# A change to a kernel

A Trainium2 kernel in raw Bass. Each change is traced through the code before it is run; then its result is given, and at the end why.

## The inputs

From the reference program:

~~~python
kernel_name = 'mk_flamingo_gated_d1_seqx_r8_ab9dc0'
~~~

The reference program's inputs, by name, type and shape:

~~~text
x: float32 [64, 64, 128]
ctx_1024: float32 [64, 64, 128]
g_xattn: float32 [1]
g_ffn: float32 [1]
L0_xattn_Wq: float32 [128, 128]
L0_xattn_bq: float32 [128]
L0_xattn_Wk: float32 [128, 128]
L0_xattn_bk: float32 [128]
L0_xattn_Wv: float32 [128, 128]
L0_xattn_bv: float32 [128]
L0_xattn_Wo: float32 [128, 128]
L0_xattn_bo: float32 [128]
L0_ffn_sg: float32 [352, 128]
L0_ffn_su: float32 [352, 128]
L0_ffn_sd: float32 [128, 352]
L0_ffn_rg: float32 [7, 352, 128]
L0_ffn_ru: float32 [7, 352, 128]
L0_ffn_rd: float32 [7, 128, 352]
L0_ffn_wr: float32 [7, 128]
L0_ffn_rb: float32 [7]
~~~

## The kernel

This version passes the check below. Parts that the changes do not touch are left out, as marked.

~~~python
from contextlib import ExitStack
import concourse.bass as bass
from concourse import mybir
F32 = mybir.dt.float32
F32R = mybir.dt.float32r
BF16 = mybir.dt.bfloat16
ALU = mybir.AluOpType
ACT = mybir.ActivationFunctionType
AX = mybir.AxisListType
P = 128
D = 128
B, L = 64, 64
H, DK = 16, 8
U = L // 2
I = 352
E = 8
GB = 8
NG = B // GB
GT = GB * L
NT = GT // P
CH = [(0, 128), (128, 128), (256, 96)]
NC_ = len(CH)
NS = E * NC_
HS = 5
VW = DK + 1
SCORES_AT = {6 + 3 * (b // 2) + b % 2: b for b in range(GB)}
TRANSPOSE_AT = {n + 1: b for n, b in SCORES_AT.items()}
CONTEXT_AT = {9 + 3 * m: m for m in range(NT)}
NORMALISE_AT = {n + 1: m for n, m in CONTEXT_AT.items()}
PROJECT_AT = {n + 2: m for n, m in CONTEXT_AT.items()}
QEXP_AT = {n - 3: b for n, b in SCORES_AT.items()}
BIG = 1e30
EPS = 1e-5
SCALE = float(DK) ** -0.5
def gated_block(nc, x, ctxT, gates, wq, bq, wk, bk, wv, bv, wo, bo, wgu, wd, wrT, rb, out):
    st = ExitStack()
    with st:
        def sb(name, shape, dt=F32):
            return st.enter_context(nc.sbuf_tensor(name, shape, dt))
        def sem(name):
            return st.enter_context(nc.semaphore(name))
        bank = [st.enter_context(nc.psum_tensor(f"bank{i}", [P, 512], F32)) for i in range(8)]
        ident = sb("ident", [P, P])
        quadpick = sb("quadpick", [P, GB, 4, L], BF16)
        picked = sb("picked", [P, GB, 4])
        quadmask = sb("quadmask", [P, 4])
        headsum = sb("headsum", [P, GB, P])
        rowmask = sb("rowmask", [P, 4])
        halfmask = sb("halfmask", [P, 2])
        pick16 = sb("pick16", [16, E, P], F32R)
# ... lines 51 to 53 left out
        bqk = sb("bqk", [P, 2])
# ... lines 55 to 63 left out
        GUW = E * 2 * I
        gu_hi = sb("gu_hi", [P, GUW], F32R)
        gu_lo = sb("gu_lo", [P, GUW], F32R)
        wd_hi = sb("wd_hi", [P, NC_, E * D], F32R)
        wd_lo = sb("wd_lo", [P, NC_, E * D], F32R)
# ... lines 69 to 83 left out
        qsq = xnT
# ... lines 85 to 89 left out
        bias = sb("bias", [P, L])
        seld = sb("seld", [P, 2, L])
        selP = sb("selP", [P, NT, H])
        vblk = sb("vblk", [P, GB * 8, 2, VW])
        mx = sb("mx", [P, 2, 8])
        prob = sb("prob", [P, 2, 8, L])
        pick16f = prob[0:16].rearrange("p s a k -> p (s a k)").rearrange("p (e n) -> p e n", e=E)
        probT = sb("probT", [P, 2, 512])
        vtmp = probT[:, 0].rearrange("p (b d) -> p b d", b=4)
# ... lines 99 to 105 left out
        lg = sb("lg", [P, NT, 7])
        lt = sb("lt", [P, NT, 7])
        oh1 = sb("oh1", [P, NT, 7])
        oh2 = sb("oh2", [P, NT, 7])
        rs = sb("rs", [P, 8, NT])
        W = sb("W", [P, NT, 8])
        W16 = sb("W16", [P, NT, 16])
        whi = sb("whi", [P, NT, 8], F32R)
        WT = sb("WT", [16, GT], F32R)
        work = sb("work", [P, 7168])
        wB = work[:, 0:1024].rearrange("p (s t) -> p s t", s=2)
        acc = work[:, 1024:1536]
        yw = work[:, 1536:2048]
        fin = work[:, 2048:2560].rearrange("p (m d) -> p m d", m=NT)
        x2keep = work[:, 2560:3072].rearrange("p (m d) -> p m d", m=NT)
        tg = work[:, 4096:5120].rearrange("p (s t) -> p s t", s=2)
        ag = work[:, 5120:6144].rearrange("p (s t) -> p s t", s=2)
        hg = work[:, 6144:7168].rearrange("p (s t) -> p s t", s=2)
        h_hi = sb("h_hi", [P, HS, GT], F32R)
        h_lo = sb("h_lo", [P, HS, GT], F32R)
        small_in = sem("small_in")
        wqkv_in = sem("wqkv_in")
        wgt_a_in = sem("wgt_a_in")
        wgt_b_in = sem("wgt_b_in")
        wgt_c_in = sem("wgt_c_in")
        wgt_c2_in = sem("wgt_c2_in")
        c_ident = sem("c_ident")
        c_gp = sem("c_gp")
        c_masks = sem("c_masks")
        c_zero = sem("c_zero")
        c_pick = sem("c_pick")
        rowmask_ok = sem("rowmask_ok")
        pick_ok = sem("pick_ok")
        tgate_ok = sem("tgate_ok")
        tbo_ok = sem("tbo_ok")
        wr_ok = sem("wr_ok")
        wgt_hi = sem("wgt_hi")
        wgt_lo = sem("wgt_lo")
        wgt_c_hi = sem("wgt_c_hi")
        wgt_c_lo = sem("wgt_c_lo")
        x_in = sem("x_in")
        ctx_in = sem("ctx_in")
        out_done = sem("out_done")
# ... lines 149 to 160 left out
        qsq_ok = sem("qsq_ok")
# ... lines 162 to 170 left out
        vtmp_ok = sem("vtmp_ok")
        vblk_ok = sem("vblk_ok")
# ... lines 173 to 195 left out
        lg_ok = sem("lg_ok")
        rt_ok = sem("rt_ok")
        dif_ok = sem("dif_ok")
        edif_ok = sem("edif_ok")
        w_ok = sem("w_ok")
# ... lines 201 to 211 left out
        lo_ok = sem("lo_ok")
# ... lines 213 to 218 left out
        arrived = sem("arrived")
# ... lines 220 to 223 left out
        def meet(eng):
            eng.drain().then_inc(arrived, 1)
            eng.wait_ge(go[eng.engine], 1)
            eng.sem_inc(go[eng.engine], -1)
        def meet_pool(gp):
            gp.drain()
            gp.wait_ge(arrived, 4)
            gp.sem_inc(arrived, -4)
            gp.sem_clear(counted)
            for sem_ in go.values():
                gp.sem_inc(sem_, 1)
        x_v = x.rearrange("(t p) d -> p t d", p=P)
        out_v = out.rearrange("(t p) d -> p t d", p=P)
        @block.sync
        def _(sp):
# ... lines 239 to 261 left out
            for dst, src in ((bqk[:, 0:1], bq.unsqueeze(1)), (bqk[:, 1:2], bk.unsqueeze(1)),
# ... lines 263 to 265 left out
                             (rb_b[:], rb.unsqueeze(0).broadcast_to([P, 7])),
                             (gate_in[:], gates.unsqueeze(0).broadcast_to([P, 2]))):
                sp.dma_start(dst, src).then_inc(small_in, 16)
            half = GUW // 2
            sp.dma_start(work[:, 0:half], wgu[:, 0:half]).then_inc(wgt_a_in, 16)
            sp.dma_start(work[:, half:GUW], wgu[:, half:GUW]).then_inc(wgt_b_in, 16)
            sp.dma_start(work[0:96, GUW:GUW + E * D].rearrange("p (e h) -> p e h", e=E),
                         wd[:, 256:352, :].rearrange("e i h -> i e h")).then_inc(wgt_c2_in, 16)
            next_group(1)
            sp.wait_ge(wgt_hi, 1)
            sp.wait_ge(wgt_lo, 1)
            for c in range(2):
                sp.dma_start(work[:, c * E * D:(c + 1) * E * D].rearrange("p (e h) -> p e h", e=E),
                             wd[:, c * P:(c + 1) * P, :].rearrange("e i h -> i e h")).then_inc(wgt_c_in, 16)
            sp.wait_ge(x_in, 32)
            sp.wait_ge(ctx_in, 64)
            meet(sp)
# ... lines 283 to 299 left out
        def _(gp):
# ... lines 301 to 317 left out
            gp.affine_select(out=pick16f, in_=pick16f, compare_op=ALU.not_equal, fill=1.0, base=-E,
                             pattern=[[-1, E], [0, P]], channel_multiplier=1).then_inc(c_pick, 1)
            def expand_queries(b):
                gp.tensor_tensor(
                    qexp[:, b], q[:, b * L:(b + 1) * L].unsqueeze(1).broadcast_to([P, 4, L]),
                    rowmask[:].unsqueeze(2).broadcast_to([P, 4, L]), ALU.mult).then_inc(qexp_ok, 1)
            def spread_values(hv):
                gp.wait_ge(vtmp_ok, hv + 1)
                for px in range(2):
                    src = vtmp.rearrange("p b (j x c d) -> p (b j) x c d", j=4, x=2, c=2)[:, :, px]
                    dst = vblk[:, hv * 32:hv * 32 + 32, px, 0:DK].rearrange("p (n c) d -> p n c d", c=2)
                    gp.tensor_scalar(dst, src, halfmask[:, px:px + 1], None, ALU.mult).then_inc(vblk_ok, 1)
            def attend(n):
                if n == 0:
                    gp.wait_ge(var_ok, 1)
                    gp.tensor_tensor(rstd[:], ve[:], negh[:], ALU.pow).then_inc(rstd_ok, 1)
                if n == 1:
                    gp.wait_ge(tbo_ok, 1)
                    gp.tensor_tensor(xpb[:], xg[:], tbo[:].unsqueeze(1).broadcast_to([P, NT, D]),
                                     ALU.add).then_inc(xpb_ok, 1)
                if n == 2:
                    gp.wait_ge(q_ok, 1)
                    gp.tensor_tensor(qsq[:], q[:], q[:], ALU.mult).then_inc(qsq_ok, 1)
                    gp.wait_ge(rowmask_ok, 1)
                    gp.wait_ge(c_zero, 8)
                if n in QEXP_AT:
                    expand_queries(QEXP_AT[n])
                if n == 5:
                    spread_values(0)
                if n == 7:
                    spread_values(1)
                if n == 21:
                    gp.wait_ge(var2_ok, 1)
                    gp.tensor_tensor(rstd2[:], ve2[:], negh[:], ALU.pow).then_inc(rstd2_ok, 1)
            def weights_lo():
                half = GUW // 2
                for k in range(2):
                    gp.wait_ge(wgt_hi, k + 1)
                    gp.tensor_tensor(gu_lo[:, k * half:(k + 1) * half], work[:, k * half:(k + 1) * half],
                                     gu_hi[:, k * half:(k + 1) * half].bitcast(F32),
                                     ALU.subtract).then_inc(wgt_lo, 1)
                gp.wait_ge(wgt_c_hi, 1)
                gp.tensor_tensor(wd_lo[0:96, 2], work[0:96, GUW:GUW + E * D], wd_hi[0:96, 2].bitcast(F32),
                                 ALU.subtract).then_inc(wgt_c_lo, 1)
                for c in range(2):
                    gp.wait_ge(wgt_c_hi, c + 2)
                    gp.tensor_tensor(wd_lo[:, c], work[:, c * E * D:(c + 1) * E * D],
                                     wd_hi[:, c].bitcast(F32), ALU.subtract).then_inc(wgt_c_lo, 1)
            def lo_part(n):
                w = CH[n % 3][1]
                gp.wait_ge(hi_ok, n + 1)
                gp.tensor_tensor(h_lo[0:w, n % HS], hg[0:w, n % 2], h_hi[0:w, n % HS].bitcast(F32),
                                 ALU.subtract).then_inc(lo_ok, 1)
            def add_expert(e):
                gp.wait_ge(yw_ok, e + 1)
                if e == 0:
                    gp.tensor_copy(acc, yw).then_inc(acc_ok, 1)
                else:
                    gp.wait_ge(acc_ok, e)
                    gp.tensor_tensor(acc, acc, yw, ALU.add).then_inc(acc_ok, 1)
            def iteration(experts, attention):
                for n in range(NS):
                    if attention and n == 0:
                        attend(0)
                    if experts and n >= 1:
                        lo_part(n - 1)
                    if experts and n % 3 == 2 and n >= 5:
                        add_expert((n - 5) // 3)
                    if attention and n > 0:
                        attend(n)
                if experts:
                    lo_part(NS - 1)
                    add_expert(E - 1)
            iteration(False, True)
            weights_lo()
            meet_pool(gp)
            iteration(True, True)
            meet_pool(gp)
# ... lines 396 to 400 left out
        def _(act):
            act.wait_ge(small_in, 16 * 7)
            act.activation(tgate[:], gate_in[:], ACT.Tanh).then_inc(tgate_ok, 1)
            def weights_hi():
                half = GUW // 2
                for k, arrived in enumerate((wgt_a_in, wgt_b_in)):
                    act.wait_ge(arrived, 16)
                    act.copy(gu_hi[:, k * half:(k + 1) * half],
                             work[:, k * half:(k + 1) * half]).then_inc(wgt_hi, 1)
                act.wait_ge(wgt_c2_in, 16)
                act.copy(wd_hi[0:96, 2], work[0:96, GUW:GUW + E * D]).then_inc(wgt_c_hi, 1)
                act.wait_ge(wgt_c_in, 32)
                for c in range(2):
                    act.copy(wd_hi[:, c], work[:, c * E * D:(c + 1) * E * D]).then_inc(wgt_c_hi, 1)
            def probT_copy(b):
                act.wait_ge(pT_ps, b + 1)
                if b == 0:
                    act.wait_ge(vblk_ok, 4)
                if b >= 2:
                    act.wait_ge(pv_ps, b - 1)
                act.copy(probT[:, b % 2], bank[6][:]).then_inc(pT_ok, 1)
# ... lines 422 to 426 left out
            def round_h(n):
                w = CH[n % 3][1]
                act.wait_ge(h_ok, n + 1)
                if n >= HS:
                    act.wait_ge(y_ps, (n - HS) // 3 + 1)
                act.copy(h_hi[0:w, n % HS], hg[0:w, n % 2]).then_inc(hi_ok, 1)
# ... lines 433 to 438 left out
            def weight_copy(e):
                act.wait_ge(wB_ps, e + 1)
                act.copy(wB[:, e % 2], bank[4][:]).then_inc(wB_ok, 1)
            def attend(n):
                if n == 1:
                    act.wait_ge(xnT_ps, 1)
                    act.copy(xnT[:], bank[5][:]).then_inc(xnT_ok, 1)
                if n == 2:
                    act.wait_ge(q_ps, 1)
                    act.activation(q[:], bank[6][:], ACT.Identity, bias=bqk[:, 0:1]).then_inc(q_ok, 1)
                    act.wait_ge(c_zero, 1)
                    for j in range(4):
                        r = slice(32 * j, 32 * j + 32)
                        act.activation(kquad[r, j], bank[7][r, :], ACT.Identity,
                                       bias=bqk[r, 1:2]).then_inc(k_ok, 1)
            def exponentials(b):
                act.wait_ge(sub_ok, b + 1)
                act.activation(prob[:, b % 2], prob[:, b % 2], ACT.Exp, scale=SCALE).then_inc(exp_ok, 1)
            def iteration(experts, attention):
                for n in range(NS):
# ... lines 459 to 466 left out
                    if experts:
                        if n >= 1:
                            round_h(n - 1)
                        if n == 2:
                            act.wait_ge(wT_ps, 1)
                            act.copy(WT[:], bank[4][0:16, :]).then_inc(wT_ok, 1)
                        if n == 1:
                            act.wait_ge(dif_ok, 1)
                            act.activation(rs[:, 3], rs[:, 2], ACT.Exp).then_inc(edif_ok, 1)
                        if n % 3 == 0 and n >= 3:
                            weight_copy(n // 3 - 1)
                    if attention:
                        attend(n)
                if experts:
                    weight_copy(E - 1)
                    round_h(NS - 1)
                if attention:
                    act.wait_ge(xn2T_ps, 1)
                    if experts:
                        act.wait_ge(u_ps, NS)
                    act.copy(xhi[:], bank[6][:]).then_inc(xhi_ok, 1)
            iteration(False, True)
            weights_hi()
            meet(act)
            iteration(True, True)
            meet(act)
# ... lines 493 to 497 left out
        def _(dve):
# ... lines 499 to 502 left out
            dve.wait_ge(c_zero, 4)
            dve.memset(halfmask[0:64, 0:1], 1.0).then_inc(c_zero, 1)
            dve.memset(halfmask[64:128, 1:2], 1.0).then_inc(c_zero, 1)
            dve.memset(vblk[0:64, :, 0, DK:VW], 1.0).then_inc(c_zero, 1)
            dve.memset(vblk[64:128, :, 1, DK:VW], 1.0).then_inc(c_zero, 1)
            dve.wait_ge(c_ident, 1)
            dve.tensor_reduce(picked[:], ident[:].rearrange("p (b j r) -> p b r j", b=GB, j=4), AX.X,
                              ALU.add).then_inc(c_zero, 1)
            dve.tensor_reduce(quadmask[:], ident[:].rearrange("p (b j r) -> p j b r", b=GB, j=4), AX.XY,
                              ALU.add).then_inc(c_zero, 1)
            dve.wait_ge(c_zero, 10)
            dve.tensor_copy(quadpick[:], picked[:].unsqueeze(3).broadcast_to([P, GB, 4, L])).then_inc(c_zero, 1)
            dve.wait_ge(c_masks, 1)
            dve.tensor_reduce(rowmask[:], headsum[:, 0, 0:H].rearrange("p (j r) -> p r j", r=4), AX.X,
                              ALU.add).then_inc(rowmask_ok, 1)
            dve.wait_ge(c_pick, 1)
            dve.tensor_copy(pick16[:], pick16f).then_inc(pick_ok, 1)
            def first_norm():
                for m in range(NT):
                    i = dve.bn_stats(stats[:, m], xg[:, m])
                i.then_inc(bn_ok, 1)
                dve.wait_ge(bn_ok, 1)
                for m in range(NT):
                    i = dve.bn_aggr(mv[:, m], stats[:, m])
                i.then_inc(mv_ok, 1)
                dve.wait_ge(mv_ok, 1)
                dve.tensor_scalar(ve[:], mv[:, :, 1], EPS, None, ALU.add).then_inc(var_ok, 1)
                dve.wait_ge(rstd_ok, 1)
                for m in range(NT):
                    i = dve.tensor_scalar(xn[:, m], xg[:, m], mv[:, m, 0:1], rstd[:, m:m + 1],
                                          ALU.subtract, ALU.mult)
                i.then_inc(xn_ok, 1)
# ... lines 535 to 605 left out
            def second_norm():
                dve.wait_ge(rstd2_ok, 1)
                for m in range(NT):
                    i = dve.tensor_scalar(xn2[:, m], x2[:, m], mv2[:, m, 0:1], rstd2[:, m:m + 1],
                                          ALU.subtract, ALU.mult)
                i.then_inc(xn2_ok, 1)
            def take_logits():
                dve.tensor_tensor(lg[:], bank[7][:, 0:NT * 8].rearrange("p (m e) -> p m e", e=8)[:, :, 0:7],
                                  rb_b[:].unsqueeze(1).broadcast_to([P, NT, 7]), ALU.add).then_inc(lg_ok, 1)
            def top2():
                k = [0]
                def step(ins):
                    k[0] += 1
                    ins.then_inc(rt_ok, 1)
                    dve.wait_ge(rt_ok, k[0])
                b7 = lambda a: a.unsqueeze(2).broadcast_to([P, NT, 7])
                first = firstof[:].unsqueeze(1).broadcast_to([P, NT, 7])
                m1, m2, dif, edif, den, w1, w2, v = (rs[:, i] for i in range(8))
                dve.wait_ge(lg_ok, 1)
                for top, pick in ((m1, oh1), (m2, oh2)):
                    step(dve.tensor_reduce(top, lg[:], AX.X, ALU.max))
                    step(dve.tensor_tensor(lt[:], lg[:], b7(top), ALU.is_equal))
                    step(dve.tensor_tensor(lt[:], lt[:], first, ALU.mult))
                    step(dve.tensor_reduce(v, lt[:], AX.X, ALU.max))
                    step(dve.tensor_tensor(pick[:], lt[:], b7(v), ALU.is_equal))
                    if pick is oh1:
                        dve.scalar_tensor_tensor(lg[:], oh1[:], -BIG, lg[:], ALU.mult, ALU.add).then_inc(w_ok, 1)
                        dve.wait_ge(w_ok, 1)
                dve.tensor_tensor(dif, m2, m1, ALU.subtract).then_inc(dif_ok, 1)
                dve.wait_ge(edif_ok, 1)
                dve.tensor_scalar(den, edif, 1.0, 2.0, ALU.add, ALU.mult).then_inc(w_ok, 1)
                dve.wait_ge(w_ok, 2)
                dve.reciprocal(w1, den).then_inc(w_ok, 1)
                dve.wait_ge(w_ok, 3)
                dve.tensor_tensor(w2, edif, w1, ALU.mult).then_inc(w_ok, 1)
                dve.tensor_tensor(oh1[:], oh1[:], b7(w1), ALU.mult).then_inc(w_ok, 1)
                dve.wait_ge(w_ok, 5)
                dve.tensor_tensor(oh2[:], oh2[:], b7(w2), ALU.mult).then_inc(w_ok, 1)
                dve.wait_ge(w_ok, 6)
                dve.tensor_tensor(W[:, :, 1:8], oh1[:], oh2[:], ALU.add).then_inc(w_ok, 1)
                dve.wait_ge(w_ok, 7)
                dve.tensor_copy(whi[:], W[:]).then_inc(w_ok, 1)
                dve.wait_ge(w_ok, 8)
                dve.tensor_copy(W16[:, :, 0:8], whi[:].bitcast(F32))
                dve.tensor_tensor(W16[:, :, 8:16], W[:], whi[:].bitcast(F32), ALU.subtract).then_inc(var_w, 1)
            def weigh(e):
                dve.wait_ge(y_ps, e + 1)
                dve.wait_ge(wB_ok, e + 1)
                if e >= 1:
                    dve.wait_ge(acc_ok, e)
                dve.tensor_tensor(yw, bank[4][:], wB[:, e % 2], ALU.mult).then_inc(yw_ok, 1)
# ... lines 657 to 674 left out
            def attend(n):
                if n == 3:
                    choose()
                if n == 4:
                    value_bias(0)
                if n == 5:
                    query_mask()
                if n == 6:
                    value_bias(1)
                if n in SCORES_AT:
                    softmax_shift(SCORES_AT[n])
                if n in PROJECT_AT:
                    residual(PROJECT_AT[n])
                if n == 20:
                    second_var()
                if n == 21:
                    second_norm()
            def iteration(experts, attention, finishing):
                if experts:
                    take_logits()
                for n in range(NS):
                    if attention and n == 0:
                        first_norm()
                    if attention and n in NORMALISE_AT:
                        normalise(NORMALISE_AT[n])
                    if experts:
                        hidden(n)
                        if n == 0:
                            if finishing:
                                finish(1)
                                dve.wait_ge(fin_ok, 1)
                            dve.tensor_copy(x2keep, x2[:]).then_inc(keep_ok, 1)
                            top2()
                        if n % 3 == 2 and n >= 5:
                            weigh((n - 5) // 3)
                    if attention:
                        attend(n)
                if attention:
                    dve.wait_ge(xhi_ok, 1)
                    dve.tensor_tensor(xlo[:], bank[6][:], xhi[:].bitcast(F32), ALU.subtract).then_inc(xlo_ok, 1)
                if experts:
                    weigh(E - 1)
            once()
            dve.wait_ge(x_in, 16)
            iteration(False, True, False)
# ... lines 720 to 728 left out
        def _(pe):
            def values(hv):
                if hv:
                    pe.wait_ge(vtmp_ok, 1)
                else:
                    pe.wait_ge(k_ok, 4)
                for b in range(4):
                    i = pe.matmul(bank[7][:, b * D:(b + 1) * D],
                                  ctx[:, hv * 4 + b].rearrange("p a l -> p (a l)"), wv_sb[:],
                                  start=True, stop=True)
                i.then_inc(v_ps, 1)
# ... lines 740 to 753 left out
            def prob_transposes(b):
                pe.wait_ge(exp_ok, b + 1)
                if b == 0:
                    pe.wait_ge(selP_ok, 2)
                else:
                    pe.wait_ge(pT_ok, b)
                for j in range(4):
                    i = pe.transpose(bank[6][:, j * P:(j + 1) * P],
                                     prob[:, b % 2, 2 * j:2 * j + 2].rearrange("p a k -> p (a k)"), ident[:])
                i.then_inc(pT_ps, 1)
            def context(b):
                pe.wait_ge(pT_ok, b + 1)
                pe.wait_ge(vblk_ok, 2 * (b // 4) + 2)
                if b == 0:
                    pe.wait_ge(vtmp_ok, 2)
                elif b % 2 == 0:
                    pe.wait_ge(x2_ok, b // 2)
                r = slice(64 * (b % 2), 64 * (b % 2) + 64)
                for n in range(8):
                    i = pe.matmul(bank[7][r, n * 2 * VW:(n + 1) * 2 * VW], probT[:, b % 2, n * 64:(n + 1) * 64],
                                  vblk[:, b * 8 + n].rearrange("p x v -> p (x v)"), start=True, stop=True)
                i.then_inc(pv_ps, 1)
# ... lines 776 to 781 left out
            def second_transposes():
                pe.wait_ge(xn2_ok, 1)
                pe.wait_ge(pT_ok, GB)
                for m in range(NT):
                    i = pe.transpose(bank[6][:, m * P:(m + 1) * P], xn2[:, m], ident[:])
                i.then_inc(xn2T_ps, 1)
# ... lines 788 to 799 left out
            def spread_weight(e):
                if e == 0:
                    pe.wait_ge(wT_ok, 1)
                else:
                    pe.wait_ge(yw_ok, e)
                pe.matmul(bank[4][:], pick16[:, e], WT[:], start=True, stop=True).then_inc(wB_ps, 1)
# ... lines 806 to 812 left out
                    for k, (wt, xx) in enumerate(((gu_hi, xhi), (gu_hi, xlo), (gu_lo, xhi))):
                        i = pe.matmul(bank[bk_][0:w, :], wt[:, o:o + w], xx[:], start=k == 0, stop=k == 2)
                    i.then_inc(sem_, 1)
            def down(e):
                pe.wait_ge(lo_ok, 3 * e + 3)
                pe.wait_ge(wB_ok, e + 1)
                for c in range(3):
                    w = CH[c][1]
                    sl = (3 * e + c) % HS
                    for k, (wt, hh) in enumerate(((wd_hi, h_hi), (wd_hi, h_lo), (wd_lo, h_hi))):
                        i = pe.matmul(bank[4][:], wt[0:w, c, e * D:(e + 1) * D], hh[0:w, sl],
                                      start=c == 0 and k == 0, stop=c == 2 and k == 2)
                i.then_inc(y_ps, 1)
# ... lines 826 to 831 left out
            def attend(n):
# ... lines 833 to 848 left out
                if n == 5:
                    pe.wait_ge(seld_ok, 1)
                    pe.transpose(bank[6][:, 0:P], seld[:].rearrange("p a l -> p (a l)"),
                                 ident[:]).then_inc(selT_ps, 1)
                    values(1)
                if n in SCORES_AT:
                    scores(SCORES_AT[n])
                if n in TRANSPOSE_AT:
                    prob_transposes(TRANSPOSE_AT[n])
                if n in CONTEXT_AT:
                    context(2 * CONTEXT_AT[n])
                    context(2 * CONTEXT_AT[n] + 1)
                if n in NORMALISE_AT:
                    ctx_transpose(NORMALISE_AT[n])
                if n in PROJECT_AT:
                    project(PROJECT_AT[n])
            def iteration(experts, attention, finishing):
                for n in range(NS):
                    if experts:
                        gate_up(n)
                        if n == 0 and finishing:
                            sum_transposes(1)
                        if n == 2:
                            if finishing:
                                pe.wait_ge(fin_ok, 1)
                            weight_transposes()
                        if n % 3 == 0 and n >= 3:
                            spread_weight(n // 3 - 1)
                        if n % 3 == 1 and n >= 4:
                            down((n - 4) // 3)
                    if attention:
                        if experts and n == 1:
                            pe.wait_ge(lg_ok, 1)
                        attend(n)
                if attention:
                    second_transposes()
                if experts:
                    spread_weight(E - 1)
                    down(E - 1)
                if attention:
                    logits()
            pe.wait_ge(c_ident, 1)
            pe.wait_ge(c_masks, 1)
            pe.wait_ge(c_zero, 11)
            pe.wait_ge(wqkv_in, 64)
            pe.wait_ge(ctx_in, 32)
            pe.wait_ge(wr_ok, 2)
            iteration(False, True, False)
            meet(pe)
            pe.wait_ge(pick_ok, 1)
            pe.wait_ge(wgt_lo, 2)
            pe.wait_ge(wgt_c_lo, 3)
            iteration(True, True, False)
            meet(pe)
            with pe.Fori(2, NG):
# ... lines 904 to 908 left out
def kernel(**inputs):
# ... lines 910 to 917 left out
    down = np.concatenate([a["L0_ffn_sd"][None], a["L0_ffn_rd"]])
# ... lines 919 to 930 left out
    args = [nc.dram_tensor(f"in_{k}", v.shape, _mybir.dt.from_np(v.dtype), kind="ExternalInput").ap()
            for k, v in arrays.items()]
    y = nc.dram_tensor("out_y", (B * L, D), _mybir.dt.float32, kind="ExternalOutput").ap()
# ... lines 934 to 937 left out
~~~

## The check

Each version is built for the chip and then run in the instruction-level simulator with its race detector on. The run must end, and the outputs must be finite and agree with the reference within bounds. A version can fail by a data race, a semaphore race, a deadlock, NaN or inf, wrong values, a read of memory that it has not written, or a refusal by the build. The simulator fills memory that was never written with NaN and refuses most reads of bytes that still belong to an earlier tile.

## Change 1, to the kernel above

~~~diff
--- before.py
+++ after.py
@@ -21,14 +21,20 @@
 CH = [(0, 128), (128, 128), (256, 96)]
 NC_ = len(CH)
 NS = E * NC_
-HS = 5
+HS = 7
 VW = DK + 1
-SCORES_AT = {6 + 3 * (b // 2) + b % 2: b for b in range(GB)}
+SCORES_AT = {8 + 3 * (b // 2) + b % 2: b for b in range(GB)}
 TRANSPOSE_AT = {n + 1: b for n, b in SCORES_AT.items()}
-CONTEXT_AT = {9 + 3 * m: m for m in range(NT)}
+CONTEXT_AT = {11 + 3 * m: m for m in range(NT)}
 NORMALISE_AT = {n + 1: m for n, m in CONTEXT_AT.items()}
 PROJECT_AT = {n + 2: m for n, m in CONTEXT_AT.items()}
 QEXP_AT = {n - 3: b for n, b in SCORES_AT.items()}
+DOWN_AT = {7: 0, 9: 1, **{3 * e + 4: e for e in range(2, E - 1)}}
+SPREAD_AT = {n - 1: e for n, e in DOWN_AT.items()}
+WEIGH_AT = {n + 1: e for n, e in DOWN_AT.items()}
+WT_AT = 6
+GUP = 4
+SPLIT_AT = {8 + 2 * k: k for k in range(GUP + NC_)}
 BIG = 1e30
 EPS = 1e-5
 SCALE = float(DK) ** -0.5
@@ -112,23 +118,19 @@
         W16 = sb("W16", [P, NT, 16])
         whi = sb("whi", [P, NT, 8], F32R)
         WT = sb("WT", [16, GT], F32R)
-        work = sb("work", [P, 7168])
+        work = sb("work", [P, 6144])
         wB = work[:, 0:1024].rearrange("p (s t) -> p s t", s=2)
         acc = work[:, 1024:1536]
         yw = work[:, 1536:2048]
         fin = work[:, 2048:2560].rearrange("p (m d) -> p m d", m=NT)
         x2keep = work[:, 2560:3072].rearrange("p (m d) -> p m d", m=NT)
-        tg = work[:, 4096:5120].rearrange("p (s t) -> p s t", s=2)
-        ag = work[:, 5120:6144].rearrange("p (s t) -> p s t", s=2)
-        hg = work[:, 6144:7168].rearrange("p (s t) -> p s t", s=2)
+        tg = work[:, 3072:4096].rearrange("p (s t) -> p s t", s=2)
+        ag = work[:, 4096:5120].rearrange("p (s t) -> p s t", s=2)
+        hg = work[:, 5120:6144].rearrange("p (s t) -> p s t", s=2)
         h_hi = sb("h_hi", [P, HS, GT], F32R)
         h_lo = sb("h_lo", [P, HS, GT], F32R)
         small_in = sem("small_in")
         wqkv_in = sem("wqkv_in")
-        wgt_a_in = sem("wgt_a_in")
-        wgt_b_in = sem("wgt_b_in")
-        wgt_c_in = sem("wgt_c_in")
-        wgt_c2_in = sem("wgt_c2_in")
         c_ident = sem("c_ident")
         c_gp = sem("c_gp")
         c_masks = sem("c_masks")
@@ -139,10 +141,10 @@
         tgate_ok = sem("tgate_ok")
         tbo_ok = sem("tbo_ok")
         wr_ok = sem("wr_ok")
+        gu_in = [sem(f"gu_in{k}") for k in range(GUP)]
+        wd_in = [sem(f"wd_in{c}") for c in range(NC_)]
         wgt_hi = sem("wgt_hi")
         wgt_lo = sem("wgt_lo")
-        wgt_c_hi = sem("wgt_c_hi")
-        wgt_c_lo = sem("wgt_c_lo")
         x_in = sem("x_in")
         ctx_in = sem("ctx_in")
         out_done = sem("out_done")
@@ -232,6 +234,12 @@
             gp.sem_clear(counted)
             for sem_ in go.values():
                 gp.sem_inc(sem_, 1)
+        def raw_and_hi(k):
+            if k < GUP:
+                cols = slice(k * (GUW // GUP), (k + 1) * (GUW // GUP))
+                return gu_lo[:, cols], gu_hi[:, cols]
+            c = k - GUP
+            return wd_lo[0:CH[c][1], c], wd_hi[0:CH[c][1], c]
         x_v = x.rearrange("(t p) d -> p t d", p=P)
         out_v = out.rearrange("(t p) d -> p t d", p=P)
         @block.sync
@@ -266,17 +274,14 @@
                              (rb_b[:], rb.unsqueeze(0).broadcast_to([P, 7])),
                              (gate_in[:], gates.unsqueeze(0).broadcast_to([P, 2]))):
                 sp.dma_start(dst, src).then_inc(small_in, 16)
-            half = GUW // 2
-            sp.dma_start(work[:, 0:half], wgu[:, 0:half]).then_inc(wgt_a_in, 16)
-            sp.dma_start(work[:, half:GUW], wgu[:, half:GUW]).then_inc(wgt_b_in, 16)
-            sp.dma_start(work[0:96, GUW:GUW + E * D].rearrange("p (e h) -> p e h", e=E),
-                         wd[:, 256:352, :].rearrange("e i h -> i e h")).then_inc(wgt_c2_in, 16)
+            w = GUW // GUP
+            for k in range(GUP):
+                sp.dma_start(gu_lo[:, k * w:(k + 1) * w],
+                             wgu[:, k * w:(k + 1) * w].bitcast(F32R)).then_inc(gu_in[k], 16)
+            for c, (c0, w) in enumerate(CH):
+                sp.dma_start(wd_lo[0:w, c].rearrange("p (e h) -> p e h", e=E),
+                             wd[:, c0:c0 + w, :].rearrange("e i h -> i e h").bitcast(F32R)).then_inc(wd_in[c], 16)
             next_group(1)
-            sp.wait_ge(wgt_hi, 1)
-            sp.wait_ge(wgt_lo, 1)
-            for c in range(2):
-                sp.dma_start(work[:, c * E * D:(c + 1) * E * D].rearrange("p (e h) -> p e h", e=E),
-                             wd[:, c * P:(c + 1) * P, :].rearrange("e i h -> i e h")).then_inc(wgt_c_in, 16)
             sp.wait_ge(x_in, 32)
             sp.wait_ge(ctx_in, 64)
             meet(sp)
@@ -321,12 +326,6 @@
                 gp.tensor_tensor(
                     qexp[:, b], q[:, b * L:(b + 1) * L].unsqueeze(1).broadcast_to([P, 4, L]),
                     rowmask[:].unsqueeze(2).broadcast_to([P, 4, L]), ALU.mult).then_inc(qexp_ok, 1)
-            def spread_values(hv):
-                gp.wait_ge(vtmp_ok, hv + 1)
-                for px in range(2):
-                    src = vtmp.rearrange("p b (j x c d) -> p (b j) x c d", j=4, x=2, c=2)[:, :, px]
-                    dst = vblk[:, hv * 32:hv * 32 + 32, px, 0:DK].rearrange("p (n c) d -> p n c d", c=2)
-                    gp.tensor_scalar(dst, src, halfmask[:, px:px + 1], None, ALU.mult).then_inc(vblk_ok, 1)
             def attend(n):
                 if n == 0:
                     gp.wait_ge(var_ok, 1)
@@ -337,32 +336,16 @@
                                      ALU.add).then_inc(xpb_ok, 1)
                 if n == 2:
                     gp.wait_ge(q_ok, 1)
-                    gp.tensor_tensor(qsq[:], q[:], q[:], ALU.mult).then_inc(qsq_ok, 1)
                     gp.wait_ge(rowmask_ok, 1)
-                    gp.wait_ge(c_zero, 8)
                 if n in QEXP_AT:
                     expand_queries(QEXP_AT[n])
-                if n == 5:
-                    spread_values(0)
-                if n == 7:
-                    spread_values(1)
-                if n == 21:
+                if n == 22:
                     gp.wait_ge(var2_ok, 1)
                     gp.tensor_tensor(rstd2[:], ve2[:], negh[:], ALU.pow).then_inc(rstd2_ok, 1)
-            def weights_lo():
-                half = GUW // 2
-                for k in range(2):
-                    gp.wait_ge(wgt_hi, k + 1)
-                    gp.tensor_tensor(gu_lo[:, k * half:(k + 1) * half], work[:, k * half:(k + 1) * half],
-                                     gu_hi[:, k * half:(k + 1) * half].bitcast(F32),
-                                     ALU.subtract).then_inc(wgt_lo, 1)
-                gp.wait_ge(wgt_c_hi, 1)
-                gp.tensor_tensor(wd_lo[0:96, 2], work[0:96, GUW:GUW + E * D], wd_hi[0:96, 2].bitcast(F32),
-                                 ALU.subtract).then_inc(wgt_c_lo, 1)
-                for c in range(2):
-                    gp.wait_ge(wgt_c_hi, c + 2)
-                    gp.tensor_tensor(wd_lo[:, c], work[:, c * E * D:(c + 1) * E * D],
-                                     wd_hi[:, c].bitcast(F32), ALU.subtract).then_inc(wgt_c_lo, 1)
+            def weights_lo(k):
+                raw, hi = raw_and_hi(k)
+                gp.wait_ge(wgt_hi, k + 1)
+                gp.tensor_tensor(raw, raw.bitcast(F32), hi.bitcast(F32), ALU.subtract).then_inc(wgt_lo, 1)
             def lo_part(n):
                 w = CH[n % 3][1]
                 gp.wait_ge(hi_ok, n + 1)
@@ -381,15 +364,16 @@
                         attend(0)
                     if experts and n >= 1:
                         lo_part(n - 1)
-                    if experts and n % 3 == 2 and n >= 5:
-                        add_expert((n - 5) // 3)
+                    if experts and n in WEIGH_AT:
+                        add_expert(WEIGH_AT[n])
                     if attention and n > 0:
                         attend(n)
+                    if not experts and n in SPLIT_AT:
+                        weights_lo(SPLIT_AT[n])
                 if experts:
                     lo_part(NS - 1)
                     add_expert(E - 1)
             iteration(False, True)
-            weights_lo()
             meet_pool(gp)
             iteration(True, True)
             meet_pool(gp)
@@ -401,17 +385,16 @@
         def _(act):
             act.wait_ge(small_in, 16 * 7)
             act.activation(tgate[:], gate_in[:], ACT.Tanh).then_inc(tgate_ok, 1)
-            def weights_hi():
-                half = GUW // 2
-                for k, arrived in enumerate((wgt_a_in, wgt_b_in)):
-                    act.wait_ge(arrived, 16)
-                    act.copy(gu_hi[:, k * half:(k + 1) * half],
-                             work[:, k * half:(k + 1) * half]).then_inc(wgt_hi, 1)
-                act.wait_ge(wgt_c2_in, 16)
-                act.copy(wd_hi[0:96, 2], work[0:96, GUW:GUW + E * D]).then_inc(wgt_c_hi, 1)
-                act.wait_ge(wgt_c_in, 32)
-                for c in range(2):
-                    act.copy(wd_hi[:, c], work[:, c * E * D:(c + 1) * E * D]).then_inc(wgt_c_hi, 1)
+            def weights_hi(k):
+                raw, hi = raw_and_hi(k)
+                act.wait_ge(gu_in[k] if k < GUP else wd_in[k - GUP], 16)
+                act.copy(hi, raw.bitcast(F32)).then_inc(wgt_hi, 1)
+            def spread_values(hv):
+                act.wait_ge(vtmp_ok, hv + 1)
+                for px in range(2):
+                    src = vtmp.rearrange("p b (j x c d) -> p (b j) x c d", j=4, x=2, c=2)[:, :, px]
+                    dst = vblk[:, hv * 32:hv * 32 + 32, px, 0:DK].rearrange("p (n c) d -> p n c d", c=2)
+                    act.activation(dst, src, ACT.Copy, scale=halfmask[:, px:px + 1]).then_inc(vblk_ok, 1)
             def probT_copy(b):
                 act.wait_ge(pT_ps, b + 1)
                 if b == 0:
@@ -446,11 +429,16 @@
                 if n == 2:
                     act.wait_ge(q_ps, 1)
                     act.activation(q[:], bank[6][:], ACT.Identity, bias=bqk[:, 0:1]).then_inc(q_ok, 1)
+                    act.activation(qsq[:], bank[6][:], ACT.Square, bias=bqk[:, 0:1]).then_inc(qsq_ok, 1)
                     act.wait_ge(c_zero, 1)
                     for j in range(4):
                         r = slice(32 * j, 32 * j + 32)
                         act.activation(kquad[r, j], bank[7][r, :], ACT.Identity,
                                        bias=bqk[r, 1:2]).then_inc(k_ok, 1)
+                if n == 5:
+                    spread_values(0)
+                if n == 7:
+                    spread_values(1)
             def exponentials(b):
                 act.wait_ge(sub_ok, b + 1)
                 act.activation(prob[:, b % 2], prob[:, b % 2], ACT.Exp, scale=SCALE).then_inc(exp_ok, 1)
@@ -467,26 +455,27 @@
                     if experts:
                         if n >= 1:
                             round_h(n - 1)
-                        if n == 2:
+                        if n == WT_AT:
                             act.wait_ge(wT_ps, 1)
                             act.copy(WT[:], bank[4][0:16, :]).then_inc(wT_ok, 1)
-                        if n == 1:
+                        if n == 4:
                             act.wait_ge(dif_ok, 1)
                             act.activation(rs[:, 3], rs[:, 2], ACT.Exp).then_inc(edif_ok, 1)
-                        if n % 3 == 0 and n >= 3:
-                            weight_copy(n // 3 - 1)
+                        if n in SPREAD_AT:
+                            weight_copy(SPREAD_AT[n])
                     if attention:
                         attend(n)
+                    if not experts and n in SPLIT_AT:
+                        weights_hi(SPLIT_AT[n])
                 if experts:
+                    round_h(NS - 1)
                     weight_copy(E - 1)
-                    round_h(NS - 1)
                 if attention:
                     act.wait_ge(xn2T_ps, 1)
                     if experts:
                         act.wait_ge(u_ps, NS)
                     act.copy(xhi[:], bank[6][:]).then_inc(xhi_ok, 1)
             iteration(False, True)
-            weights_hi()
             meet(act)
             iteration(True, True)
             meet(act)
@@ -505,19 +494,20 @@
             dve.memset(halfmask[64:128, 1:2], 1.0).then_inc(c_zero, 1)
             dve.memset(vblk[0:64, :, 0, DK:VW], 1.0).then_inc(c_zero, 1)
             dve.memset(vblk[64:128, :, 1, DK:VW], 1.0).then_inc(c_zero, 1)
-            dve.wait_ge(c_ident, 1)
-            dve.tensor_reduce(picked[:], ident[:].rearrange("p (b j r) -> p b r j", b=GB, j=4), AX.X,
-                              ALU.add).then_inc(c_zero, 1)
-            dve.tensor_reduce(quadmask[:], ident[:].rearrange("p (b j r) -> p j b r", b=GB, j=4), AX.XY,
-                              ALU.add).then_inc(c_zero, 1)
-            dve.wait_ge(c_zero, 10)
-            dve.tensor_copy(quadpick[:], picked[:].unsqueeze(3).broadcast_to([P, GB, 4, L])).then_inc(c_zero, 1)
-            dve.wait_ge(c_masks, 1)
-            dve.tensor_reduce(rowmask[:], headsum[:, 0, 0:H].rearrange("p (j r) -> p r j", r=4), AX.X,
-                              ALU.add).then_inc(rowmask_ok, 1)
-            dve.wait_ge(c_pick, 1)
-            dve.tensor_copy(pick16[:], pick16f).then_inc(pick_ok, 1)
-            def first_norm():
+            def masks():
+                dve.wait_ge(c_ident, 1)
+                dve.tensor_reduce(picked[:], ident[:].rearrange("p (b j r) -> p b r j", b=GB, j=4), AX.X,
+                                  ALU.add).then_inc(c_zero, 1)
+                dve.tensor_reduce(quadmask[:], ident[:].rearrange("p (b j r) -> p j b r", b=GB, j=4), AX.XY,
+                                  ALU.add).then_inc(c_zero, 1)
+                dve.wait_ge(c_zero, 10)
+                dve.tensor_copy(quadpick[:], picked[:].unsqueeze(3).broadcast_to([P, GB, 4, L])).then_inc(c_zero, 1)
+                dve.wait_ge(c_masks, 1)
+                dve.tensor_reduce(rowmask[:], headsum[:, 0, 0:H].rearrange("p (j r) -> p r j", r=4), AX.X,
+                                  ALU.add).then_inc(rowmask_ok, 1)
+                dve.wait_ge(c_pick, 1)
+                dve.tensor_copy(pick16[:], pick16f).then_inc(pick_ok, 1)
+            def first_stats():
                 for m in range(NT):
                     i = dve.bn_stats(stats[:, m], xg[:, m])
                 i.then_inc(bn_ok, 1)
@@ -527,6 +517,7 @@
                 i.then_inc(mv_ok, 1)
                 dve.wait_ge(mv_ok, 1)
                 dve.tensor_scalar(ve[:], mv[:, :, 1], EPS, None, ALU.add).then_inc(var_ok, 1)
+            def first_norm():
                 dve.wait_ge(rstd_ok, 1)
                 for m in range(NT):
                     i = dve.tensor_scalar(xn[:, m], xg[:, m], mv[:, m, 0:1], rstd[:, m:m + 1],
@@ -612,40 +603,40 @@
             def take_logits():
                 dve.tensor_tensor(lg[:], bank[7][:, 0:NT * 8].rearrange("p (m e) -> p m e", e=8)[:, :, 0:7],
                                   rb_b[:].unsqueeze(1).broadcast_to([P, NT, 7]), ALU.add).then_inc(lg_ok, 1)
-            def top2():
-                k = [0]
-                def step(ins):
-                    k[0] += 1
+            b7 = lambda a: a.unsqueeze(2).broadcast_to([P, NT, 7])
+            m1, m2, dif, edif, den, w1, w2, v = (rs[:, i] for i in range(8))
+            def pick_expert(top, pick, k):
+                def step(i, ins):
                     ins.then_inc(rt_ok, 1)
-                    dve.wait_ge(rt_ok, k[0])
-                b7 = lambda a: a.unsqueeze(2).broadcast_to([P, NT, 7])
+                    dve.wait_ge(rt_ok, 5 * k + i)
                 first = firstof[:].unsqueeze(1).broadcast_to([P, NT, 7])
-                m1, m2, dif, edif, den, w1, w2, v = (rs[:, i] for i in range(8))
-                dve.wait_ge(lg_ok, 1)
-                for top, pick in ((m1, oh1), (m2, oh2)):
-                    step(dve.tensor_reduce(top, lg[:], AX.X, ALU.max))
-                    step(dve.tensor_tensor(lt[:], lg[:], b7(top), ALU.is_equal))
-                    step(dve.tensor_tensor(lt[:], lt[:], first, ALU.mult))
-                    step(dve.tensor_reduce(v, lt[:], AX.X, ALU.max))
-                    step(dve.tensor_tensor(pick[:], lt[:], b7(v), ALU.is_equal))
-                    if pick is oh1:
-                        dve.scalar_tensor_tensor(lg[:], oh1[:], -BIG, lg[:], ALU.mult, ALU.add).then_inc(w_ok, 1)
-                        dve.wait_ge(w_ok, 1)
+                dve.wait_ge(lg_ok, k + 1)
+                step(1, dve.tensor_reduce(top, lg[:], AX.X, ALU.max))
+                step(2, dve.tensor_tensor(lt[:], lg[:], b7(top), ALU.is_equal))
+                step(3, dve.tensor_tensor(lt[:], lt[:], first, ALU.mult))
+                step(4, dve.tensor_reduce(v, lt[:], AX.X, ALU.max))
+                step(5, dve.tensor_tensor(pick[:], lt[:], b7(v), ALU.is_equal))
+            def first_expert():
+                pick_expert(m1, oh1, 0)
+                dve.scalar_tensor_tensor(lg[:], oh1[:], -BIG, lg[:], ALU.mult, ALU.add).then_inc(lg_ok, 1)
+            def second_expert():
+                pick_expert(m2, oh2, 1)
                 dve.tensor_tensor(dif, m2, m1, ALU.subtract).then_inc(dif_ok, 1)
+            def expert_weights():
                 dve.wait_ge(edif_ok, 1)
                 dve.tensor_scalar(den, edif, 1.0, 2.0, ALU.add, ALU.mult).then_inc(w_ok, 1)
+                dve.wait_ge(w_ok, 1)
+                dve.reciprocal(w1, den).then_inc(w_ok, 1)
                 dve.wait_ge(w_ok, 2)
-                dve.reciprocal(w1, den).then_inc(w_ok, 1)
-                dve.wait_ge(w_ok, 3)
                 dve.tensor_tensor(w2, edif, w1, ALU.mult).then_inc(w_ok, 1)
                 dve.tensor_tensor(oh1[:], oh1[:], b7(w1), ALU.mult).then_inc(w_ok, 1)
+                dve.wait_ge(w_ok, 4)
+                dve.tensor_tensor(oh2[:], oh2[:], b7(w2), ALU.mult).then_inc(w_ok, 1)
                 dve.wait_ge(w_ok, 5)
-                dve.tensor_tensor(oh2[:], oh2[:], b7(w2), ALU.mult).then_inc(w_ok, 1)
+                dve.tensor_tensor(W[:, :, 1:8], oh1[:], oh2[:], ALU.add).then_inc(w_ok, 1)
                 dve.wait_ge(w_ok, 6)
-                dve.tensor_tensor(W[:, :, 1:8], oh1[:], oh2[:], ALU.add).then_inc(w_ok, 1)
+                dve.tensor_copy(whi[:], W[:]).then_inc(w_ok, 1)
                 dve.wait_ge(w_ok, 7)
-                dve.tensor_copy(whi[:], W[:]).then_inc(w_ok, 1)
-                dve.wait_ge(w_ok, 8)
                 dve.tensor_copy(W16[:, :, 0:8], whi[:].bitcast(F32))
                 dve.tensor_tensor(W16[:, :, 8:16], W[:], whi[:].bitcast(F32), ALU.subtract).then_inc(var_w, 1)
             def weigh(e):
@@ -685,35 +676,46 @@
                     softmax_shift(SCORES_AT[n])
                 if n in PROJECT_AT:
                     residual(PROJECT_AT[n])
-                if n == 20:
+                if n == 22:
                     second_var()
-                if n == 21:
-                    second_norm()
             def iteration(experts, attention, finishing):
                 if experts:
                     take_logits()
                 for n in range(NS):
                     if attention and n == 0:
-                        first_norm()
+                        first_stats()
                     if attention and n in NORMALISE_AT:
                         normalise(NORMALISE_AT[n])
                     if experts:
+                        if n in WEIGH_AT:
+                            weigh(WEIGH_AT[n])
+                        if attention and n == NS - 1:
+                            second_norm()
                         hidden(n)
-                        if n == 0:
+                        if n == 1:
                             if finishing:
                                 finish(1)
                                 dve.wait_ge(fin_ok, 1)
                             dve.tensor_copy(x2keep, x2[:]).then_inc(keep_ok, 1)
-                            top2()
-                        if n % 3 == 2 and n >= 5:
-                            weigh((n - 5) // 3)
+                        if n == 2:
+                            first_expert()
+                        if n == 4:
+                            second_expert()
+                        if n == 5:
+                            expert_weights()
+                    elif n == NS - 1:
+                        second_norm()
+                    if attention and n == 0:
+                        first_norm()
                     if attention:
+                        if not experts and n == 1:
+                            masks()
                         attend(n)
+                if experts:
+                    weigh(E - 1)
                 if attention:
                     dve.wait_ge(xhi_ok, 1)
                     dve.tensor_tensor(xlo[:], bank[6][:], xhi[:].bitcast(F32), ALU.subtract).then_inc(xlo_ok, 1)
-                if experts:
-                    weigh(E - 1)
             once()
             dve.wait_ge(x_in, 16)
             iteration(False, True, False)
@@ -813,10 +815,12 @@
                     for k, (wt, xx) in enumerate(((gu_hi, xhi), (gu_hi, xlo), (gu_lo, xhi))):
                         i = pe.matmul(bank[bk_][0:w, :], wt[:, o:o + w], xx[:], start=k == 0, stop=k == 2)
                     i.then_inc(sem_, 1)
-            def down(e):
-                pe.wait_ge(lo_ok, 3 * e + 3)
+            def down(e, between=None):
                 pe.wait_ge(wB_ok, e + 1)
                 for c in range(3):
+                    pe.wait_ge(lo_ok, 3 * e + c + 1)
+                    if between is not None and c == 2:
+                        between()
                     w = CH[c][1]
                     sl = (3 * e + c) % HS
                     for k, (wt, hh) in enumerate(((wd_hi, h_hi), (wd_hi, h_lo), (wd_lo, h_hi))):
@@ -853,8 +857,6 @@
                     values(1)
                 if n in SCORES_AT:
                     scores(SCORES_AT[n])
-                if n in TRANSPOSE_AT:
-                    prob_transposes(TRANSPOSE_AT[n])
                 if n in CONTEXT_AT:
                     context(2 * CONTEXT_AT[n])
                     context(2 * CONTEXT_AT[n] + 1)
@@ -862,42 +864,46 @@
                     ctx_transpose(NORMALISE_AT[n])
                 if n in PROJECT_AT:
                     project(PROJECT_AT[n])
+                if n in TRANSPOSE_AT:
+                    prob_transposes(TRANSPOSE_AT[n])
             def iteration(experts, attention, finishing):
                 for n in range(NS):
                     if experts:
                         gate_up(n)
                         if n == 0 and finishing:
                             sum_transposes(1)
-                        if n == 2:
+                        if n == WT_AT:
                             if finishing:
                                 pe.wait_ge(fin_ok, 1)
                             weight_transposes()
-                        if n % 3 == 0 and n >= 3:
-                            spread_weight(n // 3 - 1)
-                        if n % 3 == 1 and n >= 4:
-                            down((n - 4) // 3)
+                        if n in SPREAD_AT:
+                            spread_weight(SPREAD_AT[n])
+                        if n in DOWN_AT:
+                            down(DOWN_AT[n])
                     if attention:
                         if experts and n == 1:
                             pe.wait_ge(lg_ok, 1)
+                        if not experts:
+                            if n == 3:
+                                pe.wait_ge(c_masks, 1)
+                            if n == 8:
+                                pe.wait_ge(c_zero, 11)
                         attend(n)
-                if attention:
-                    second_transposes()
                 if experts:
                     spread_weight(E - 1)
-                    down(E - 1)
+                    down(E - 1, second_transposes if attention else None)
+                elif attention:
+                    second_transposes()
                 if attention:
                     logits()
             pe.wait_ge(c_ident, 1)
-            pe.wait_ge(c_masks, 1)
-            pe.wait_ge(c_zero, 11)
             pe.wait_ge(wqkv_in, 64)
             pe.wait_ge(ctx_in, 32)
             pe.wait_ge(wr_ok, 2)
             iteration(False, True, False)
             meet(pe)
             pe.wait_ge(pick_ok, 1)
-            pe.wait_ge(wgt_lo, 2)
-            pe.wait_ge(wgt_c_lo, 3)
+            pe.wait_ge(wgt_lo, GUP + NC_)
             iteration(True, True, False)
             meet(pe)
             with pe.Fori(2, NG):
~~~

### Trace

1. The diff, hunk by hunk.
- Constants: `HS` 5→7, the score/context tables move by two trips, and `DOWN_AT`, `SPREAD_AT`, `WEIGH_AT`, `WT_AT`, `GUP`, `SPLIT_AT` are new.
- `work` goes 7168→6144 columns; `tg`, `ag`, `hg` move down 1024.
- Semaphores: six `wgt_*` go, `gu_in[4]` and `wd_in[3]` come.
- `raw_and_hi(k)`: views of `gu_lo`/`gu_hi` and `wd_lo`/`wd_hi`.
- SP: weights are DMAed straight into `gu_lo`, `wd_lo`.
- GpSimd: `spread_values`, `qsq` and the `c_zero` wait leave; `weights_lo(k)` works in place inside the loop; `add_expert` uses `WEIGH_AT`; rstd2 moves to n=22.
- ACT: `weights_hi(k)`, `spread_values`, `qsq` by Square; WT copy at 6, Exp at 4, `weight_copy` by `SPREAD_AT`; tail reordered.
- DVE: `masks()` at n=1, top-2 in three parts, `weigh` by `WEIGH_AT` before `hidden`, `second_norm` at 23.
- PE: `down` waits per chunk and takes `between`; `prob_transposes` goes last in `attend`; spread/down by tables; `c_masks` and `c_zero` waits moved inside.

2. Space. `h_hi` and `h_lo` grow by 2 slots × 512 × 4 B each, 8192 B together; `work` shrinks by 4096 B. Net growth is 4096 B per partition. Many allocations are left out, so no total can be formed. The new work views end at 3072+3·1024 = 6144, exactly the new width, and `x2keep` ends at 3072, so they do not overlap.

3. Weight split. SP increments `gu_in[k]`/`wd_in[c]` by 16, one semaphore per DMA, and ACT waits 16 on each. The Trainium skill's DMA page says only the full 16 means all data has landed; that is what is waited on. ACT's `act.copy(hi, raw.bitcast(F32))` increments `wgt_hi`; GpSimd waits `k + 1` before overwriting raw. `SPLIT_AT` is {8:0, 10:1, …, 20:6}, seven pieces, so `wgt_lo` reaches 7 = `GUP + NC_`, which PE awaits. Piece 6 covers partitions 0:96 in all three places, and chunk 2 is read with w=96. Both sides of the DMA are F32R, so no cast is asked of the SP queue. Closed.

4. `qsq` on ACT. `qsq` aliases `xnT`. Can the Square overwrite it while PE still reads it? ACT waits `q_ps` first, and the old GpSimd write hung on `q_ok`, which followed that same wait. Bank 6 is now read once more after `q_ok`. Which write comes next? The printed one is the `seld` transpose at n=5, behind `seld_ok`. PE's `values(0)` also awaits `k_ok` 4, and those four increments come after the Square on ACT's FIFO. PE's lines for trips before 5 are partly left out.

5. `spread_values` on ACT. Who makes `halfmask` and the `vblk` ones visible without `gp.wait_ge(c_zero, 8)`? DVE's `masks()` at n=1 waits `c_zero` 10, which includes these four memsets, and the awaited `vtmp_ok` comes from `value_bias` at n=4 on DVE, later. Closed. `pick16f` aliases `prob`; `masks()` copies it at n=1, before the first printed shift at n=8.

6. Routing. `rt_ok` runs 1..5, then 6..10 via `5 * k + i`. `lg_ok` is 1 after `take_logits`, 2 after the masking update, and `second_expert` waits 2. `w_ok`: den 1, w1 2, w2 and oh1 4, oh2 5, W 6, whi 7; each wait matches. `dif_ok` is raised at DVE n=4 and awaited at ACT n=4; `hidden(4)` precedes it and its tanh call sits in left-out ACT lines, so that order is only partly visible.

7. H slots. `round_h(7)` waits `y_ps` (0)//3+1 = 1, and `down(0)` is at trip 7. `round_h(10)` waits 2, with `down(1)` at 9. `round_h(22)` waits (15)//3+1 = 6, with `down(5)` at 19. The slot counts themselves agree with the experts using them.

8. The tables expanded.
- `DOWN_AT`: 7:0, 9:1, then 3e+4 for e=2..6, that is 10:2, 13:3, 16:4, 19:5, 22:6.
- `SPREAD_AT` (minus one): 6:0, 8:1, 9:2, 12:3, 15:4, 18:5, 21:6.
- `WEIGH_AT` (plus one): 8:0, 10:1, 11:2, 14:3, 17:4, 20:5, 23:6.
Trip 9 appears in both `SPREAD_AT` (expert 2) and `DOWN_AT` (expert 1).

9. PE by hand in `iteration(True, True, False)`.
- n=6: `weight_transposes`, then `spread_weight(0)` waits `wT_ok` 1; ACT n=6 supplies it and then copies wB for expert 0.
- n=7: `down(0)` waits `wB_ok` 1 and `lo_ok` 1..3, sets `y_ps` to 1.
- n=8: `spread_weight(1)` waits `yw_ok` 1. DVE n=8 runs `weigh(0)` on `y_ps` 1 and gives it. This passes.
- n=9: the code tests `if n in SPREAD_AT:` before `if n in DOWN_AT:`. So `spread_weight(2)` runs first and executes `pe.wait_ge(yw_ok, e)` with e=2.

10. Can `yw_ok` reach 2 there? Its printed increment is in `weigh`, once per expert, so the second comes from `weigh(1)`, at DVE n=10. That begins `dve.wait_ge(y_ps, e + 1)`, i.e. `y_ps` ≥ 2. `y_ps` is incremented by `i.then_inc(y_ps, 1)` at the end of `down`, and the second is from `down(1)`, the next statement on PE at n=9, behind the blocked wait. PE waits for DVE, DVE for PE.

11. Could a leftover count satisfy it? The first iteration has experts False, so no `weigh` or `down` runs before this one and `yw_ok` starts at zero. The old schedule spread expert e+1 at trip 3e+6, after `down(e)` at 3e+4, so it had no such cycle. At 12, `spread_weight(3)` waits `yw_ok` 3, with `down(2)` at 10, so only the pair at trip 9 is inverted.

12. Remaining: the final `spread_weight(7)` follows `down(6)` at 22 and `weigh(6)` at 23; `between` runs `second_transposes` before chunk 2, needing `xn2_ok` from DVE n=23 and `pT_ok` 8, neither of which needs `down(7)`. The moved `prob_transposes` follows `project`; ACT's order there is left out.

13. Weighing. The cycle at PE n=9 is certain on every schedule: PE's wait for `yw_ok` 2 stands in front of the only work that can lead to it. No printed line gives an earlier race; the 4 KiB growth is the only possible earlier refusal, and cannot be totalled. The forecast is that the run stops in the first iteration with experts, with PE, DVE and then the others waiting for ever.

Verdict before the run: it deadlocks (chance of passing: 2 in 100).

### Result

The version was refused by the build.

~~~text
ValueError: only gpsimd can initiate dmas that cast (dtypes that differ, or float32r to float32r), but attempted to cast in_=AP(tensor=DRamTensorHandle(name='in_wgu', shape=VecI64([128, 5632]), dtype=dt.float32r, base_partition=0, manual_sbuf_range=None, manual_base_name=None, donated_from=None), offset=0, ap=[[5632, 128], [1, 1408]], const_val=None, runtime_checks=(), dep_tracking_offset=None) to out=AP(tensor=SBTensorHandle(name='gu_lo', shape=VecI64([128, 5632]), dtype=dt.float32r, base_partition=0, manual_sbuf_range=None, manual_base_name=None, donated_from=None), offset=0, ap=[[5632, 128], [1, 1408]], const_val=None, runtime_checks=(), dep_tracking_offset=None)
  line 940, in kernel: gated_block(nc, *args, y)
  line 245, in gated_block: @block.sync
  line 279, in _: sp.dma_start(gu_lo[:, k * w:(k + 1) * w],
~~~

## Trying a fix

The build refuses the first weight DMA on SP: only gpsimd may cast, and float32r to float32r counts as a cast. `gu_lo` is F32R, and change 1 views `wgu` through `.bitcast(F32R)`; 1408 is GUW / GUP = 5632 / 4. Step 3 wrongly took equal dtypes as safe. The `wd_lo` DMA repeats the slip. Both sides must be F32, which moves the same bytes and suits the F32 reads of `raw`; moving the DMAs to gpsimd would change their queue. Behind it stands the cycle of steps 9 and 10. Reordering trip 9 is insufficient: `weigh(1)` follows DVE's `attend(9)`, whose `softmax_shift(1)` likely needs PE's `scores(1)`, after the spread. Expert 2's down must move to trip 11, putting its spread at 10.

~~~diff
--- before.py
+++ after.py
@@ -30,5 +30,5 @@
 PROJECT_AT = {n + 2: m for n, m in CONTEXT_AT.items()}
 QEXP_AT = {n - 3: b for n, b in SCORES_AT.items()}
-DOWN_AT = {7: 0, 9: 1, **{3 * e + 4: e for e in range(2, E - 1)}}
+DOWN_AT = {7: 0, 9: 1, 11: 2, **{3 * e + 4: e for e in range(3, E - 1)}}
 SPREAD_AT = {n - 1: e for n, e in DOWN_AT.items()}
 WEIGH_AT = {n + 1: e for n, e in DOWN_AT.items()}
@@ -277,9 +277,9 @@
             w = GUW // GUP
             for k in range(GUP):
-                sp.dma_start(gu_lo[:, k * w:(k + 1) * w],
-                             wgu[:, k * w:(k + 1) * w].bitcast(F32R)).then_inc(gu_in[k], 16)
+                sp.dma_start(gu_lo[:, k * w:(k + 1) * w].bitcast(F32),
+                             wgu[:, k * w:(k + 1) * w]).then_inc(gu_in[k], 16)
             for c, (c0, w) in enumerate(CH):
-                sp.dma_start(wd_lo[0:w, c].rearrange("p (e h) -> p e h", e=E),
-                             wd[:, c0:c0 + w, :].rearrange("e i h -> i e h").bitcast(F32R)).then_inc(wd_in[c], 16)
+                sp.dma_start(wd_lo[0:w, c].bitcast(F32).rearrange("p (e h) -> p e h", e=E),
+                             wd[:, c0:c0 + w, :].rearrange("e i h -> i e h")).then_inc(wd_in[c], 16)
             next_group(1)
             sp.wait_ge(x_in, 32)
~~~

F32 on both sides leaves no cast, and GpSimd still writes the final F32R values. Expert 2 now spreads at 10, goes down at 11 and is weighed at 12; `spread_weight(3)` at 12 can get `yw_ok` 3 from that weighing. Slot reuse holds: `round_h(13)` comes at trip 14 and needs `y_ps` 3. The risks left are left-out ACT and PE order, the `qsq` alias and the 4096 B growth; a pass is more likely than not. Chance of passing: 66 in 100.

The patched version was refused by the build.

~~~text
DOES NOT COMPILE: [INTERNAL_ERROR] [NCC_INLA001] Unhandled exception with message: === BIR verification failed ===
Reason: Instruction output is consumed by FP32r matmult I-2593 but is not rounded to FP32r
Instruction: I-66
Opcode: DMACopy
Instruction Source: (DMACopy: I-66)Source Kernel "kernel:"File "kernel.py",line 279
Output index: 0
Argument AP:
Access Pattern: [[5632,128],[1,1408]]
Offset: 0
Memory Location: {gu_lo}@SB<0,55936>(128x22528)#Internal DebugInfo: <gu_lo||[128, 5632]>
[cut]
~~~

### A second try, on top of the first

The first try removed the cast refusal, but its patch fell short. The verifier now names DMACopy I-66, output `gu_lo`, and says that FP32r matmult I-2593 consumes it unrounded; the message is cut. An F32 DMA into an F32R matmul operand does not round, although GpSimd rewrites the bytes later. `wd_lo` has the same slip. A gpsimd cast would likely round the raw weights and empty the low half. Raw weights therefore need an F32 place of their own. `work` is unused until the expert iteration: four pieces of 1408 fill 5632 of its 6144 columns. The three `wd` chunks of 1024 reuse pieces 0 to 2, each after `wgt_hi` and `wgt_lo` reach c + 1, before `next_group(1)`, so that its left-out waits cannot delay them.

~~~diff
--- before.py
+++ after.py
@@ -238,7 +238,9 @@
             if k < GUP:
                 cols = slice(k * (GUW // GUP), (k + 1) * (GUW // GUP))
-                return gu_lo[:, cols], gu_hi[:, cols]
+                return work[:, cols], gu_hi[:, cols], gu_lo[:, cols]
             c = k - GUP
-            return wd_lo[0:CH[c][1], c], wd_hi[0:CH[c][1], c]
+            w = CH[c][1]
+            c0 = c * (GUW // GUP)
+            return work[0:w, c0:c0 + E * D], wd_hi[0:w, c], wd_lo[0:w, c]
         x_v = x.rearrange("(t p) d -> p t d", p=P)
         out_v = out.rearrange("(t p) d -> p t d", p=P)
@@ -277,8 +279,10 @@
             w = GUW // GUP
             for k in range(GUP):
-                sp.dma_start(gu_lo[:, k * w:(k + 1) * w].bitcast(F32),
+                sp.dma_start(raw_and_hi(k)[0],
                              wgu[:, k * w:(k + 1) * w]).then_inc(gu_in[k], 16)
             for c, (c0, w) in enumerate(CH):
-                sp.dma_start(wd_lo[0:w, c].bitcast(F32).rearrange("p (e h) -> p e h", e=E),
+                sp.wait_ge(wgt_hi, c + 1)
+                sp.wait_ge(wgt_lo, c + 1)
+                sp.dma_start(raw_and_hi(GUP + c)[0].rearrange("p (e h) -> p e h", e=E),
                              wd[:, c0:c0 + w, :].rearrange("e i h -> i e h")).then_inc(wd_in[c], 16)
             next_group(1)
@@ -344,7 +348,7 @@
                     gp.tensor_tensor(rstd2[:], ve2[:], negh[:], ALU.pow).then_inc(rstd2_ok, 1)
             def weights_lo(k):
-                raw, hi = raw_and_hi(k)
+                raw, hi, lo = raw_and_hi(k)
                 gp.wait_ge(wgt_hi, k + 1)
-                gp.tensor_tensor(raw, raw.bitcast(F32), hi.bitcast(F32), ALU.subtract).then_inc(wgt_lo, 1)
+                gp.tensor_tensor(lo, raw, hi.bitcast(F32), ALU.subtract).then_inc(wgt_lo, 1)
             def lo_part(n):
                 w = CH[n % 3][1]
@@ -387,7 +391,7 @@
             act.activation(tgate[:], gate_in[:], ACT.Tanh).then_inc(tgate_ok, 1)
             def weights_hi(k):
-                raw, hi = raw_and_hi(k)
+                raw, hi, _ = raw_and_hi(k)
                 act.wait_ge(gu_in[k] if k < GUP else wd_in[k - GUP], 16)
-                act.copy(hi, raw.bitcast(F32)).then_inc(wgt_hi, 1)
+                act.copy(hi, raw).then_inc(wgt_hi, 1)
             def spread_values(hv):
                 act.wait_ge(vtmp_ok, hv + 1)
~~~

Only GpSimd now writes `gu_lo` and `wd_lo`, with F32R output as in the passing kernel, and the DMAs are F32 to F32. Chunk c is sent after piece c is split at trip 8, 10 or 12 and needed at 16, 18 or 20, so no cycle forms. `meet` keeps expert writes to `work` later. The risks are that `next_group(1)` is sent later and that the left-out order may hide a deadlock or race. Chance of passing: 68 in 100.

The patched version passed the check.

The pass confirms F32 staging in `work` and the new `DOWN_AT` together, neither tested alone nor run on a chip. It cures the fault but gives up the DMA straight into `gu_lo` and `wd_lo`, and `next_group(1)` now waits for three splits. That placement, and `softmax_shift(1)` needing `scores(1)`, guessed at left-out lines. "must move to trip 11" is too strong: the cycle forces only that expert 2's spread come after `down(1)` and after whatever PE work `weigh(1)` depends on.

## Why change 1 failed

The Trainium skill's DMA page decides the first refusal: a float32r source is read as float32, so a float32r destination always casts, and only GpSimd's queue (SWDGE) may cast. The second rule, which stopped the first try, is the verifier's: a DMA from a kernel input that writes an FP32r matmul operand must round it to FP32r. Before the change the DMAs wrote `work`, plain F32, and ACT and GpSimd computed the F32R halves, which kept both rules.

On a chip. The build refuses this version, so no program exists and nothing reaches a chip.

The trace in hindsight. Step 3 went wrong: "Both sides of the DMA are F32R, so no cast is asked of the SP queue." The printed declaration of `gu_lo`, the issuer `sp.dma_start` and the DMA page's float32r rule decided the case before the run. Step 13 was then false in calling the 4 KiB growth "the only possible earlier refusal", and its forecast and the verdict of a deadlock were false for this run: the build refused the version and nothing ran.

The cycle of steps 8 to 11 still follows from the printed lines, though no run showed it. The patched version does not have it: `11: 2` in `DOWN_AT` puts `spread_weight(2)` at trip 10, after `down(1)` at 9, and `weigh(1)` at DVE trip 10 can then run.

To carry over. When a change points a DMA at a float32r tensor, check which engine issues it: the transfer counts as a cast even from a float32r source, so SP or ACT cannot issue it. Viewing both sides as F32 is no way out for a DMA from a kernel input where a float32r matmul reads the tensor, since such a DMA has to round.
